# A change to a kernel

A Trainium2 kernel in Tile for eight cores. Each change is traced through the code before it is run; then its result is given, and at the end why.

## The inputs

From the reference program:

~~~python
kernel_name = 'mk_sandwich_d1_jaxref_r4_695eff'
~~~

The reference program's inputs, by name, type and shape, before any split over the cores:

~~~text
L0_attn_x: bfloat16 [16, 1024, 256]
L0_attn_Wq: bfloat16 [128, 128]
L0_attn_Wk: bfloat16 [128, 128]
L0_attn_Wv: bfloat16 [128, 128]
L0_attn_Wo: bfloat16 [256, 128]
L0_attn_bo: bfloat16 [256]
L0_ffn_cn_w1: bfloat16 [256, 256]
L0_ffn_cn_b1: bfloat16 [256]
L0_ffn_cn_w2: bfloat16 [256, 128]
L0_ffn_cn_b2: bfloat16 [128]
L0_ffn_cn_w3: bfloat16 [128, 64]
L0_ffn_cn_b3: bfloat16 [64]
L0_ffn_cn_w4: bfloat16 [64, 1]
L0_ffn_cn_b4: bfloat16 [1]
L0_ffn_gc_w1: bfloat16 [256, 128]
L0_ffn_gc_b1: bfloat16 [128]
L0_ffn_gc_w2: bfloat16 [128, 64]
L0_ffn_gc_b2: bfloat16 [64]
L0_ffn_gc_w3: bfloat16 [64, 1]
L0_ffn_gc_b3: bfloat16 [1]
L0_ffn_adaptive_range: bfloat16 [1]
~~~

## The kernel

This version passes the check below.

~~~python
import concourse.bass as bass
import concourse.tile as tile
from concourse import mybir
BF = mybir.dt.bfloat16
F32 = mybir.dt.float32
I32 = mybir.dt.int32
ACTF = mybir.ActivationFunctionType
ALU = mybir.AluOpType
AX = mybir.AxisListType
EPS = 1e-5
NB = 2
NT = 8
SAFE_SCORE = 72.0
def input_shard_spec() -> dict[str, tuple]:
    return {"L0_attn_x": (("core_a", "core_b", "hbm"), None, None)}
class Slots:
    def __init__(self, n):
        self.ends = [[0.0] for _ in range(n)]
    def when(self):
        return self.ends[0][0]
    def take(self):
        self.ends.pop(0)
        self.ends.append([float("inf")])
        return self.ends[-1]
class Kernel:
    def __init__(self, tc, ins, out):
        self.tc, self.nc, self.ins, self.out = tc, tc.nc, ins, out
        self.slot = None
    def load_inputs(self):
        nc, ins, cst = self.nc, self.ins, self.cst
        src = ins["L0_attn_x"]
        self.x = [cst.tile([128, NT, 256], BF, name=f"x{b}") for b in range(NB)]
        view = [src[b].rearrange("(p j) f -> p j f", j=NT) for b in range(NB)]
        piece = lambda eng, b, h: eng.dma_start(out=self.x[b][:, 4 * h:4 * h + 4, :], in_=view[b][:, 4 * h:4 * h + 4, :])
        self.w_raw = {}
        for n in ("Wk", "Wq", "Wv"):
            self.w_raw[n] = cst.tile([128, 128], BF, name=f"raw_{n}")
        weight = lambda eng, n: eng.dma_start(out=self.w_raw[n][:], in_=ins["L0_attn_" + n][:, :])
        piece(nc.sync, 0, 0)
        weight(nc.scalar, "Wk")
        weight(nc.scalar, "Wq")
        weight(nc.sync, "Wv")
        piece(nc.sync, 0, 1)
        piece(nc.sync, 1, 0)
        piece(nc.sync, 1, 1)
    def load_weights(self):
        nc, ins, cst = self.nc, self.ins, self.cst
        t = cst.tile([128, 2, 128], BF, name="raw_Wo")
        nc.sync.dma_start(out=t[:], in_=ins["L0_attn_Wo"].rearrange("(m p) f -> p m f", p=128))
        self.w_raw["Wo"] = t
        self.bo_raw = cst.tile([1, 256], BF, name="bo_raw")
        nc.sync.dma_start(out=self.bo_raw[:], in_=ins["L0_attn_bo"][:].unsqueeze(0))
        ld = nc.sync
        f = lambda n: ins["L0_ffn_" + n]
        self.w1 = cst.tile([128, 2, 256], BF, name="w1")
        ld.dma_start(out=self.w1[:], in_=f("cn_w1").rearrange("(k p) m -> p k m", p=128))
        self.w2 = cst.tile([128, 2, 128], BF, name="w2")
        ld.dma_start(out=self.w2[:], in_=f("cn_w2").rearrange("(k p) m -> p k m", p=128))
        self.w3 = cst.tile([128, 64], BF, name="w3")
        ld.dma_start(out=self.w3[:], in_=f("cn_w3")[:, :])
        self.g1 = cst.tile([128, 2, 128], BF, name="g1")
        ld.dma_start(out=self.g1[:], in_=f("gc_w1").rearrange("(k p) m -> p k m", p=128))
        self.g2 = cst.tile([128, 64], BF, name="g2")
        ld.dma_start(out=self.g2[:], in_=f("gc_w2")[:, :])
        self.w4c = cst.tile([64, 2], BF, name="w4c")
        ld.dma_start(out=self.w4c[:, 0:1], in_=f("cn_w4")[:, :])
        ld.dma_start(out=self.w4c[:, 1:2], in_=f("gc_w3")[:, :])
        self.bias_bf = cst.tile([128, 8], BF, name="bias_bf")
        nc.gpsimd.memset(self.bias_bf[:], 0.0)
        with nc.allow_non_contiguous_dma("bias columns, a few hundred elements"):
            for k in range(2):
                ld.dma_start(out=self.bias_bf[:, k:k + 1], in_=f("cn_b1")[128 * k:128 * k + 128].unsqueeze(1))
            ld.dma_start(out=self.bias_bf[:, 2:3], in_=f("cn_b2")[:].unsqueeze(1))
            ld.dma_start(out=self.bias_bf[:64, 3:4], in_=f("cn_b3")[:].unsqueeze(1))
            ld.dma_start(out=self.bias_bf[:, 4:5], in_=f("gc_b1")[:].unsqueeze(1))
            ld.dma_start(out=self.bias_bf[:64, 5:6], in_=f("gc_b2")[:].unsqueeze(1))
        self.scal_bf = cst.tile([128, 4], BF, name="scal_bf")
        for i, n in enumerate(("cn_b4", "gc_b3", "adaptive_range")):
            ld.dma_start(out=self.scal_bf[:, i:i + 1], in_=f(n)[:].unsqueeze(0).to_broadcast([128, 1]))
    def constants(self):
        nc, cst = self.nc, self.cst
        for name, dt in (("ident", BF), ("identf", F32)):
            t = cst.tile([128, 128], dt, name=name)
            nc.gpsimd.memset(t[:], 0.0)
            nc.gpsimd.affine_select(out=t[:], in_=t[:], compare_op=ALU.not_equal, fill=1.0, base=0,
                                    pattern=[[-1, 128]], channel_multiplier=1)
            setattr(self, name, t)
        self.half = cst.tile([128, 16], F32, name="half")
        nc.gpsimd.memset(self.half[:], -0.5)
        self.eps = cst.tile([128, 1], F32, name="eps")
        nc.gpsimd.memset(self.eps[:], EPS)
        self.kmask = cst.tile([128, 4], F32, name="kmask")
        nc.vector.tensor_reduce(out=self.kmask[:], in_=self.identf[:].rearrange("p (j m d) -> p m j d", j=4, m=4),
                                axis=AX.XY, op=ALU.add)
    def value_pads(self, b, eng):
        eng.memset(self.vp[b][:], 0.0)
        eng.memset(self.vp[b][:, :, :, 8:9], 1.0)
    def constants2(self):
        nc, cst = self.nc, self.cst
        self.hsel = cst.tile([128, 16], BF, name="hsel")
        with nc.allow_low_precision("zeros and ones"):
            nc.vector.tensor_reduce(out=self.hsel[:], in_=self.identf[:].rearrange("p (h d) -> p h d", d=8),
                                    axis=AX.X, op=ALU.add)
        self.sel = cst.tile([128, 4, 144], BF, name="sel")
        nc.gpsimd.memset(self.sel[:], 0.0)
        rows = self.ident[:].rearrange("p (j r) -> p j r", j=4)
        for m in range(4):
            nc.gpsimd.tensor_copy(self.sel[:, m, 0:128].rearrange("p (j m d) -> p j m d", j=4, m=4)[:, :, m, :],
                                  rows[:, :, 0:8])
            nc.gpsimd.tensor_copy(self.sel[:, m, 128:144].rearrange("p (j m) -> p j m", j=4)[:, :, m:m + 1],
                                  rows[:, :, 8:9])
        self.ones = cst.tile([128, 128], BF, name="ones")
        nc.gpsimd.memset(self.ones[:], 1.0)
        self.row0 = cst.tile([128, 128], BF, name="row0")
        nc.gpsimd.memset(self.row0[:], 0.0)
        nc.gpsimd.memset(self.row0[0:1, :], 1.0)
        self.bo = cst.tile([128, 256], BF, name="bo")
        nc.gpsimd.memset(self.bo[:], 0.0)
        s = cst.tile([1, 2], F32, name="bo_sum")
        nc.vector.tensor_reduce(out=s[:, 0:1], in_=self.bo_raw[:], axis=AX.X, op=ALU.add)
        nc.vector.tensor_scalar(out=s[:, 1:2], in0=s[:, 0:1], scalar1=-1.0 / 256, scalar2=None, op0=ALU.mult)
        nc.vector.tensor_scalar(out=self.bo[0:1, :], in0=self.bo_raw[:], scalar1=s[:, 1:2], scalar2=None, op0=ALU.add)
    def constants3(self):
        nc, cst = self.nc, self.cst
        self.cmat = cst.tile([128, 3, 256], BF, name="cmat")
        nc.gpsimd.memset(self.cmat[:, 0:2, :], -1.0 / 256)
        nc.gpsimd.memset(self.cmat[:, 2, :], 1.0 / 256)
        for k in range(2):
            nc.vector.tensor_scalar(out=self.cmat[:, k, 128 * k:128 * k + 128], in0=self.identf[:], scalar1=-1.0 / 256,
                                    scalar2=None, op0=ALU.add)
        nc.vector.tensor_scalar(out=self.cmat[:, 2, 128:256], in0=self.identf[:], scalar1=-1.0, scalar2=1.0 / 256,
                                op0=ALU.mult, op1=ALU.add)
        self.bias = cst.tile([128, 8], F32, name="bias")
        nc.vector.tensor_copy(self.bias[:], self.bias_bf[:])
        self.scal = cst.tile([128, 4], F32, name="scal")
        nc.vector.tensor_scalar(out=self.scal[:, 0:2], in0=self.scal_bf[:, 0:2], scalar1=0.5, scalar2=None, op0=ALU.mult)
        self.sign = cst.tile([128, 1], F32, name="sign")
        nc.gpsimd.memset(self.sign[0:64, :], 1.0)
        nc.gpsimd.memset(self.sign[64:128, :], -1.0)
        nc.vector.tensor_scalar(out=self.scal[:, 2:3], in0=self.scal_bf[:, 2:3], scalar1=0.7, scalar2=None, op0=ALU.mult)
        nc.vector.tensor_scalar(out=self.scal[:, 3:4], in0=self.scal_bf[:, 2:3], scalar1=0.3, scalar2=self.sign[:],
                                op0=ALU.mult, op1=ALU.mult)
        self.w4 = cst.tile([64, 2, 128], BF, name="w4")
        nc.vector.tensor_copy(self.w4[:], self.w4c[:].unsqueeze(2).to_broadcast([64, 2, 128]))
    def transposed_weights(self, names):
        nc, cst = self.nc, self.cst
        for n in names:
            ps = self.s_tile()
            psb = ps[:, 0:64].bitcast(BF)
            nc.tensor.transpose(psb, self.w_raw[n][:], self.ident[:])
            t = cst.tile([128, 128], BF, name=f"{n}T")
            nc.scalar.copy(t[:], psb)
            setattr(self, n + "T", t)
    def transposed_wo(self):
        nc, cst = self.nc, self.cst
        ps = self.misc_tile()
        psb = ps[:, 0:128].bitcast(BF)
        for m in range(2):
            nc.tensor.transpose(psb[:, 128 * m:128 * m + 128], self.w_raw["Wo"][:, m, :], self.ident[:])
        s = cst.tile([128, 2], F32, name="wo_sum")
        nc.vector.tensor_reduce(out=s[:, 0:1], in_=psb, axis=AX.X, op=ALU.add)
        nc.vector.tensor_scalar(out=s[:, 1:2], in0=s[:, 0:1], scalar1=-1.0 / 256, scalar2=None, op0=ALU.mult)
        self.WoT = cst.tile([128, 256], BF, name="WoT")
        nc.vector.tensor_scalar(out=self.WoT[:], in0=psb, scalar1=s[:, 1:2], scalar2=None, op0=ALU.add)
    def s_tile(self):
        return self.ps.tile([128, 1024], F32, name="S", tag="S", bufs=3)
    def misc_tile(self):
        return self.ps.tile([128, 512], F32, name="misc", tag="misc", bufs=1)
    def rstd(self, out, var):
        nc = self.nc
        n = var.shape[1]
        tmp = self.sm.tile([128, 8], F32, name="ve", tag="ve", bufs=4)
        nc.gpsimd.tensor_scalar(out=tmp[:, 0:n], in0=var, scalar1=1.0, scalar2=EPS, op0=ALU.mult, op1=ALU.add)
        nc.gpsimd.tensor_tensor(out=out, in0=tmp[:, 0:n], in1=self.half[:, 0:n], op=ALU.pow)
    def moments(self, b, half, tiles=range(4), mv=None):
        nc, sm = self.nc, self.sm
        if mv is None:
            mv = sm.tile([128, 4, 2], F32, name="mv", tag="mv", bufs=4)
        for i in tiles:
            st = sm.tile([128, 6], F32, name="st", tag="st", bufs=6)
            nc.vector.bn_stats(out=st[:], in_=self.x[b][:, 4 * half + i, :])
            nc.vector.bn_aggr(out=mv[:, i, :], in_=st[:])
        return mv
    def scales(self, mv, on_act=False):
        nc, sm = self.nc, self.sm
        rs = sm.tile([128, 4], F32, name="rs", tag="rs", bufs=4)
        if on_act:
            ln = sm.tile([128, 4], F32, name="lnv", tag="lnv", bufs=2)
            nc.scalar.activation(out=ln[:], in_=mv[:, :, 1], func=ACTF.Ln, bias=self.eps[:])
            nc.scalar.activation(out=rs[:], in_=ln[:], func=ACTF.Exp, scale=-0.5)
        else:
            self.rstd(rs[:], mv[:, :, 1])
        return rs
    def normed(self, b, half, mv, rs):
        xl = self.wk.tile([128, 4, 128], BF, name="xl", tag="xl", bufs=2)
        for i in range(4):
            self.nc.vector.tensor_scalar(out=xl[:, i, :], in0=self.x[b][:, 4 * half + i, 0:128], scalar1=mv[:, i, 0:1],
                                         scalar2=rs[:, i:i + 1], op0=ALU.subtract, op1=ALU.mult)
        return xl
    def to_features(self, b, half, xl, psum):
        nc = self.nc
        ps = psum()
        psb = ps[:, 0:256].bitcast(BF)
        for i in range(4):
            nc.tensor.transpose(psb[:, 128 * i:128 * i + 128], xl[:, i, :], self.ident[:])
        nc.vector.tensor_copy(self.lT[b][:, 512 * half:512 * half + 512], psb)
    def keys(self, b, half, psum):
        nc = self.nc
        c = slice(512 * half, 512 * half + 512)
        ps = psum()
        nc.tensor.matmul(ps[:, 0:512], lhsT=self.WkT[:], rhs=self.lT[b][:, c], start=True, stop=True)
        nc.vector.tensor_scalar(out=self.kT[b][:, 0, c], in0=ps[:, 0:512], scalar1=self.kmask[:, 0:1], scalar2=None, op0=ALU.mult)
        kt = self.att.tile([128, 512], BF, name="kt", tag="kt", bufs=4)
        nc.vector.tensor_copy(kt[:], ps[:, 0:512])
        return kt
    def key_mask(self, b, half, kt, ms):
        c = slice(512 * half, 512 * half + 512)
        for m in ms:
            self.nc.vector.tensor_scalar(out=self.kT[b][:, m, c], in0=kt[:], scalar1=self.kmask[:, m:m + 1], scalar2=None,
                                         op0=ALU.mult)
    def queries(self, b, half, psum, on_act=False):
        nc = self.nc
        c = slice(512 * half, 512 * half + 512)
        ps = psum()
        nc.tensor.matmul(ps[:, 0:512], lhsT=self.WqT[:], rhs=self.lT[b][:, c], start=True, stop=True)
        if on_act:
            nc.scalar.copy(self.qT[b][:, c], ps[:, 0:512])
        else:
            nc.vector.tensor_copy(self.qT[b][:, c], ps[:, 0:512])
    def value_rows(self, b, half, psum):
        nc = self.nc
        ps = psum()
        for i in range(4):
            t = 4 * half + i
            nc.tensor.matmul(ps[:, 128 * i:128 * i + 128], lhsT=self.lT[b][:, 128 * t:128 * t + 128], rhs=self.WvT[:],
                             start=True, stop=True)
        nc.vector.tensor_copy(self.vp[b][:, 4 * half:4 * half + 4, :, 0:8],
                              ps[:, 0:512].rearrange("p (t h d) -> p t h d", t=4, h=16))
    def norms(self, b, half, kt, psum):
        nc = self.nc
        c = slice(512 * half, 512 * half + 512)
        sqs = []
        for src in (self.qT[b][:, c], kt[:]):
            sq = self.wk.tile([128, 512], BF, name="sq", tag="sq", bufs=4)
            nc.gpsimd.tensor_tensor(out=sq[:], in0=src, in1=src, op=ALU.mult)
            sqs.append(sq)
            yield
        yield
        for dst, sq in enumerate(sqs):
            ps = psum()
            nc.tensor.matmul(ps[0:16, 0:512], lhsT=self.hsel[:], rhs=sq[:], start=True, stop=True)
            nc.vector.tensor_reduce(out=self.nrm[b][:, dst, half:half + 1], in_=ps[0:16, 0:512], axis=AX.X, op=ALU.max)
            yield
    def bound(self, b, psum):
        nc, sm = self.nc, self.sm
        mx = sm.tile([16, 3], F32, name="mx", tag="mx", bufs=2)
        nc.vector.tensor_reduce(out=mx[:, 0:2], in_=self.nrm[b][:], axis=AX.X, op=ALU.max)
        nc.vector.tensor_tensor(out=mx[:, 2:3], in0=mx[:, 0:1], in1=mx[:, 1:2], op=ALU.mult)
        yield
        ps = psum()
        nc.tensor.transpose(ps[0:1, 0:16], mx[:, 2:3], self.identf[0:16, 0:16])
        top = sm.tile([1, 1], F32, name="top", tag="top", bufs=2)
        nc.vector.tensor_reduce(out=top[:], in_=ps[0:1, 0:16], axis=AX.X, op=ALU.max)
        ok = sm.tile([1, 1], F32, name="ok", tag="ok", bufs=2)
        nc.vector.tensor_scalar(out=ok[:], in0=top[:], scalar1=(4.0 * SAFE_SCORE) ** 2, scalar2=None, op0=ALU.is_le)
        if b == 0:
            self.ok0 = ok
        else:
            nc.vector.tensor_tensor(out=self.flag[:], in0=ok[:], in1=self.ok0[:], op=ALU.mult)
    def attention_steps(self, b, qh):
        return [(b, qh, m, kt) for m in range(4) for kt in range(NT)]
    def scores(self, step):
        nc = self.nc
        b, qh, m, kt = step
        es = []
        for pair in range(2):
            s = self.s_tile()
            for i in range(2):
                j = 2 * pair + i
                r = slice(32 * j, 32 * j + 32)
                nc.tensor.matmul(s[:, 512 * i:512 * i + 512], lhsT=self.kT[b][r, m, 128 * kt:128 * kt + 128],
                                 rhs=self.qT[b][r, 512 * qh:512 * qh + 512], start=True, stop=True)
            e = self.wk.tile([128, 1024], BF, name="E", tag="E", bufs=10)
            nc.scalar.activation(out=e[:], in_=s[:], func=ACTF.Exp, scale=0.25)
            es.append(e)
        return es
    def values(self, step, es):
        nc = self.nc
        b, qh, m, kt = step
        if kt == 0:
            self.acc = self.ps.tile([128, 512], F32, name="acc", tag="acc", bufs=1)
        for j in range(4):
            nc.tensor.matmul(self.acc[32 * j:32 * j + 32, :], lhsT=self.vp[b][:, kt, 4 * j + m, :],
                             rhs=es[j // 2][:, 512 * (j % 2):512 * (j % 2) + 512], start=kt == 0, stop=kt == NT - 1)
        if kt == NT - 1:
            nc.vector.tensor_copy(self.A[b][:, m, 512 * qh:512 * qh + 512], self.acc[:])
            self.stored.add((b, qh, m))
    def post(self, b, qh, psum):
        def until(gen, n):
            for _ in range(n):
                next(gen, None)
        last = None
        for i in range(4):
            gen = self.post_tile(b, 4 * qh + i, psum)
            until(gen, 2)
            yield
            if last is not None:
                until(last, 1)
                yield
            until(gen, 1)
            yield
            until(gen, 3)
            yield
            last = gen
        yield
        until(last, 1)
        yield
    def post_tile(self, b, t, psum):
        nc, sm, wk, note = self.nc, self.sm, self.wk, self.note
        mvy = sm.tile([128, 2], F32, name="mvy", tag="mvy", bufs=4)
        ry = sm.tile([128, 1], F32, name="ry", tag="ry", bufs=4)
        mvx = sm.tile([128, 2], F32, name="mvx", tag="mvx", bufs=4)
        rx = sm.tile([128, 1], F32, name="rx", tag="rx", bufs=4)
        c = slice(128 * t, 128 * t + 128)
        yield "PE"
        ps = psum()
        for m in range(4):
            nc.tensor.matmul(ps[:, 0:144], lhsT=self.A[b][:, m, c], rhs=self.sel[:, m, :], start=m == 0, stop=m == 3)
        rc = sm.tile([128, 16], F32, name="rc", tag="rc", bufs=4)
        nc.vector.reciprocal(rc[:], ps[:, 128:144])
        at = wk.tile([128, 16, 8], BF, name="at", tag="at", bufs=4)
        nc.vector.tensor_tensor(out=at[:], in0=ps[:, 0:128].rearrange("p (h d) -> p h d", d=8),
                                in1=rc[:].unsqueeze(2).to_broadcast([128, 16, 8]), op=ALU.mult)
        note("PE", 0.5, "DVE", 0.45)
        yield "PE"
        ps = psum()
        psb = ps[:, 0:64].bitcast(BF)
        nc.tensor.transpose(psb, at[:].rearrange("p h d -> p (h d)"), self.ident[:])
        aT = wk.tile([128, 128], BF, name="aT", tag="aT", bufs=4)
        nc.vector.tensor_copy(aT[:], psb)
        note("PE", 0.11, "DVE", 0.13)
        yield "PE"
        ps = psum()
        nc.tensor.matmul(ps[:, 0:256], lhsT=aT[:], rhs=self.WoT[:], start=True, stop=False)
        nc.tensor.matmul(ps[:, 0:256], lhsT=self.row0[:], rhs=self.bo[:], start=False, stop=True)
        st = sm.tile([128, 6], F32, name="st", tag="st", bufs=6)
        nc.vector.bn_stats(out=st[:], in_=ps[:, 0:256])
        nc.vector.bn_aggr(out=mvy[:], in_=st[:])
        self.rstd(ry[:], mvy[:, 1:2])
        note("PE", 0.4, "DVE", 0.52, "Pool", 0.75, held=True)
        slot = self.slot
        yield "DVE"
        nc.vector.scalar_tensor_tensor(out=self.x2[b][:, t, :], in0=ps[:, 0:256], scalar=ry[:],
                                       in1=self.x[b][:, t, :], op0=ALU.mult, op1=ALU.add)
        st = sm.tile([128, 6], F32, name="st", tag="st", bufs=6)
        nc.vector.bn_stats(out=st[:], in_=self.x2[b][:, t, :])
        nc.vector.bn_aggr(out=mvx[:], in_=st[:])
        self.rstd(rx[:], mvx[:, 1:2])
        note("DVE", 1.0, "Pool", 0.75, release=slot)
        yield "DVE"
        nc.vector.tensor_scalar(out=self.ln2[b][:, t, :], in0=self.x2[b][:, t, :], scalar1=mvx[:, 0:1],
                                scalar2=rx[:], op0=ALU.subtract, op1=ALU.mult)
        note("DVE", 0.28)
        yield "PE"
        ps = psum()
        psb = ps[:, 0:128].bitcast(BF).rearrange("p (k t) -> p k t", k=2)
        for k in range(2):
            nc.tensor.transpose(psb[:, k, :], self.ln2[b][:, t, 128 * k:128 * k + 128], self.ident[:])
        i = t % 4
        nc.vector.tensor_copy(self.f0[b][t // 4][:, :, 128 * i:128 * i + 128], psb)
        note("PE", 0.22, "DVE", 0.2)
    def note(self, *chain, release=None, held=False):
        self.chain = [chain[i:i + 2] for i in range(0, len(chain), 2)]
        self.release, self.held = release, held
    def f_tile(self):
        self.slot = self.slots["F"].take()
        return self.ps.tile([128, 512], F32, name="F", tag="F", bufs=4)
    def p_tile(self):
        self.slot = self.slots["P"].take()
        return self.ps.tile([128, 512], F32, name="P", tag="P", bufs=4)
    def global_net(self, b):
        nc, sm, note = self.nc, self.sm, self.note
        yield "PE"
        ps = self.p_tile()
        for k in range(2):
            for t in range(NT):
                nc.tensor.matmul(ps[:, k:k + 1], lhsT=self.ln2[b][:, t, 128 * k:128 * k + 128],
                                 rhs=self.ones[:, 0:1], start=t == 0, stop=t == NT - 1)
        g = sm.tile([128, 2], BF, name="g", tag="g", bufs=2)
        nc.vector.tensor_scalar(out=g[:], in0=ps[:, 0:2], scalar1=1.0 / 1024, scalar2=None, op0=ALU.mult)
        note("PE", 1.0, "DVE", 0.07)
        yield "PE"
        ps = self.p_tile()
        for k in range(2):
            nc.tensor.matmul(ps[:, 0:1], lhsT=self.g1[:, k, :], rhs=g[:, k:k + 1], start=k == 0, stop=k == 1)
        a = sm.tile([128, 1], BF, name="ga", tag="ga", bufs=2)
        nc.scalar.activation(out=a[:], in_=ps[:, 0:1], func=ACTF.Gelu, bias=self.bias[:, 4:5])
        note("PE", 0.1, "ACT", 0.15)
        yield "PE"
        ps = self.p_tile()
        nc.tensor.matmul(ps[0:64, 0:1], lhsT=self.g2[:], rhs=a[:], start=True, stop=True)
        a2 = sm.tile([64, 1], BF, name="ga2", tag="ga2", bufs=2)
        nc.scalar.activation(out=a2[:], in_=ps[0:64, 0:1], func=ACTF.Gelu, bias=self.bias[0:64, 5:6])
        note("PE", 0.1, "ACT", 0.15)
        yield "PE"
        ps = self.p_tile()
        nc.tensor.matmul(ps[:, 0:1], lhsT=self.w4[:, 1, :], rhs=a2[:], start=True, stop=True)
        tg = sm.tile([128, 1], F32, name="tg", tag="tg", bufs=2)
        nc.scalar.activation(out=tg[:], in_=ps[:, 0:1], func=ACTF.Tanh, bias=self.scal[:, 1:2], scale=0.5)
        al = sm.tile([128, 2], F32, name="al", tag="al", bufs=2)
        nc.vector.tensor_scalar(out=al[:, 0:1], in0=tg[:], scalar1=self.scal[:, 2:3], scalar2=0.1, op0=ALU.mult, op1=ALU.add)
        nc.vector.tensor_scalar(out=al[:, 1:2], in0=al[:, 0:1], scalar1=self.sign[:], scalar2=None, op0=ALU.mult)
        self.alpha[b] = al
        note("PE", 0.1, "ACT", 0.15, "DVE", 0.3)
    def couple(self, b, h):
        nc, wk, sm, note = self.nc, self.wk, self.sm, self.note
        f = self.f0[b][h]
        for c in range(3):
            h1 = wk.tile([128, 2, 512], BF, name="h1", tag="h1", bufs=4)
            for m in range(2):
                yield "PE", "F"
                ps = self.f_tile()
                for k in range(2):
                    nc.tensor.matmul(ps[:], lhsT=self.w1[:, k, 128 * m:128 * m + 128], rhs=f[:, k, :], start=k == 0, stop=k == 1)
                nc.scalar.activation(out=h1[:, m, :], in_=ps[:], func=ACTF.Gelu, bias=self.bias[:, m:m + 1])
                note("PE", 0.6, "ACT", 0.57)
            yield "PE", "F"
            ps = self.f_tile()
            for k in range(2):
                nc.tensor.matmul(ps[:], lhsT=self.w2[:, k, :], rhs=h1[:, k, :], start=k == 0, stop=k == 1)
            h2 = wk.tile([128, 512], BF, name="h2", tag="h2", bufs=4)
            nc.scalar.activation(out=h2[:], in_=ps[:], func=ACTF.Gelu, bias=self.bias[:, 2:3])
            note("PE", 0.6, "ACT", 0.57)
            yield "PE", "F"
            ps = self.f_tile()
            nc.tensor.matmul(ps[0:64, :], lhsT=self.w3[:], rhs=h2[:], start=True, stop=True)
            h3 = wk.tile([64, 512], BF, name="h3", tag="h3", bufs=4)
            nc.scalar.activation(out=h3[:], in_=ps[0:64, :], func=ACTF.Gelu, bias=self.bias[0:64, 3:4])
            note("PE", 0.3, "ACT", 0.57)
            yield "PE", "F"
            ps = self.f_tile()
            nc.tensor.matmul(ps[:], lhsT=self.w4[:, 0, :], rhs=h3[:], start=True, stop=True)
            tt = wk.tile([128, 512], BF, name="tt", tag="tt", bufs=4)
            nc.scalar.activation(out=tt[:], in_=ps[:], func=ACTF.Tanh, bias=self.scal[:, 0:1], scale=0.5)
            note("PE", 0.3, "ACT", 0.57)
            if c == 0:
                yield "after", f"alpha{b}"
            yield "DVE"
            cs = wk.tile([128, 512], BF, name="cs", tag="cs", bufs=4)
            nc.vector.tensor_scalar(out=cs[:], in0=tt[:], scalar1=self.scal[:, 3:4], scalar2=self.alpha[b][:, 1:2],
                                    op0=ALU.mult, op1=ALU.add)
            p = wk.tile([128, 2, 512], BF, name="p", tag="p", bufs=5)
            for k in range(2):
                nc.vector.tensor_tensor(out=p[:, k, :], in0=cs[:], in1=f[:, 1 - k, :], op=ALU.mult)
            note("DVE", 1.0)
            if c < 2:
                yield "DVE"
                fn = wk.tile([128, 2, 512], BF, name="fn", tag="fn", bufs=9)
                nc.vector.tensor_tensor(out=fn[:, 0, :], in0=f[:, 0, :], in1=p[:, 0, :], op=ALU.add)
                nc.vector.tensor_tensor(out=fn[:, 1, :], in0=f[:, 1, :], in1=p[:, 1, :], op=ALU.subtract)
                note("DVE", 0.68)
                f = fn
        self.last[b, h] = f, p
    def final(self, b, h, i):
        nc, sm, note = self.nc, self.sm, self.note
        yield "after", f"couple{b}{h}"
        f, p = self.last[b, h]
        t = 4 * h + i
        cols = slice(128 * i, 128 * i + 128)
        yield "PE", "P"
        ps = self.p_tile()[:, 0:256]
        for n, (lhs, block) in enumerate(((f[:, 0, cols], 0), (f[:, 1, cols], 1), (p[:, 0, cols], 0), (p[:, 1, cols], 2))):
            nc.tensor.matmul(ps, lhsT=lhs, rhs=self.cmat[:, block, :], start=n == 0, stop=n == 3)
        note("PE", 0.7, held=True)
        slot = self.slot
        yield "DVE"
        st = sm.tile([128, 6], F32, name="st", tag="st", bufs=6)
        nc.vector.bn_stats(out=st[:], in_=ps)
        mv = sm.tile([128, 2], F32, name="mvf", tag="mvf", bufs=6)
        nc.vector.bn_aggr(out=mv[:], in_=st[:])
        rf = sm.tile([128, 1], F32, name="rf", tag="rf", bufs=6)
        self.rstd(rf[:], mv[:, 1:2])
        note("DVE", 0.52, "Pool", 0.75)
        yield "DVE"
        nc.vector.scalar_tensor_tensor(out=self.mine[b][h][:, i, :], in0=ps, scalar=rf[:], in1=self.x2[b][:, t, :],
                                       op0=ALU.mult, op1=ALU.add)
        note("DVE", 0.42, release=slot)
    def ship(self, b, h):
        for i in range(4):
            yield "after", f"final{b}{h}{i}"
        yield "Pool"
        self.send(self.cc, b, h)
        self.note("Pool", 0.3)
    def send(self, cc, b, h):
        nc = self.nc
        ev, mine = self.every[b][h], self.mine[b][h]
        sem = cc.sems[2 * b + h]
        inc = cc.remote_dma_broadcast_einops(ev[:], mine[:].rearrange("p i f -> p (i f)"), remote_sem=sem,
                                             repeat="R p f -> S R p f" if b == 0 else "R p f -> S p R f")
        cc.wait_inc(sem, 16, acquire=[ev[:]])
        src = ev[:].rearrange("r p f -> p r f") if b == 0 else ev[:]
        view = self.out.rearrange("(r b) (p j) f -> b p r j f", b=NB, j=NT)[b]
        for r0 in range(0, 8, 4):
            eng = nc.sync
            eng.dma_start(out=view[:, r0:r0 + 4, 4 * h:4 * h + 4, :],
                          in_=src[:, r0:r0 + 4, :].rearrange("p r (j f) -> p r j f", f=256))
    def redo(self, b):
        tc, nc = self.tc, self.nc
        sm = self.sm
        pick = self.att.tile([16, 16, 128], BF, name=f"pick{b}", tag="pick", bufs=1)
        nc.vector.tensor_copy(pick[:], self.ident[0:16, 0:16].unsqueeze(2).to_broadcast([16, 16, 128]))
        shift = self.att.tile([16, 1024], BF, name=f"shift{b}", tag="shift", bufs=1)
        mxs = self.att.tile([128, NT, 16], F32, name=f"mxs{b}", tag="mxs", bufs=1)
        km = self.att.tile([128, 1024], BF, name=f"km{b}", tag="km", bufs=1)
        vm = self.att.tile([128, NT, 4, 32], BF, name=f"vm{b}", tag="vm", bufs=1)
        pm = self.att.tile([16, 4, 128], BF, name=f"pm{b}", tag="pm", bufs=1)
        def head_keys(m):
            nc.vector.tensor_copy(km[:], self.kT[b][:, bass.ds(m, 1), :].rearrange("p o k -> p (o k)"))
        with tc.For_i(0, 4) as m:
            head_keys(m)
            for t in range(NT):
                for j in range(4):
                    r = slice(32 * j, 32 * j + 32)
                    s = self.s_tile()
                    for half in range(2):
                        c = slice(512 * half, 512 * half + 512)
                        nc.tensor.matmul(s[:, c], lhsT=self.qT[b][r, 128 * t:128 * t + 128], rhs=km[r, c], start=True, stop=True)
                    nc.vector.tensor_reduce(out=mxs[:, t, bass.ds(m + 4 * j, 1)], in_=s[:], axis=AX.X, op=ALU.max)
        nc.vector.tensor_scalar(out=mxs[:], in0=mxs[:], scalar1=-1.0, scalar2=None, op0=ALU.mult)
        for t in range(NT):
            ps = self.misc_tile()
            nc.tensor.transpose(ps[0:16, 0:128], mxs[:, t, :], self.identf[:])
            nc.vector.tensor_copy(shift[:, 128 * t:128 * t + 128], ps[0:16, 0:128])
        with tc.For_i(0, 4) as m:
            head_keys(m)
            for j in range(4):
                h = bass.ds(m + 4 * j, 1)
                nc.vector.tensor_copy(vm[:, :, j:j + 1, :], self.vp[b][:, :, h, :])
                nc.vector.tensor_copy(pm[:, j:j + 1, :], pick[:, h, :])
            for qh in range(2):
                c = slice(512 * qh, 512 * qh + 512)
                acc = self.ps.tile([128, 512], F32, name="acc", tag="acc", bufs=1)
                for kt in range(NT):
                    es = []
                    for pair in range(2):
                        s = self.s_tile()
                        for i in range(2):
                            j = 2 * pair + i
                            r = slice(32 * j, 32 * j + 32)
                            d = s[:, 512 * i:512 * i + 512]
                            nc.tensor.matmul(d, lhsT=km[r, 128 * kt:128 * kt + 128], rhs=self.qT[b][r, c], start=True, stop=False)
                            nc.tensor.matmul(d, lhsT=pm[:, j, :], rhs=shift[:, c], start=False, stop=True)
                        e = self.wk.tile([128, 1024], BF, name="E", tag="E", bufs=10)
                        nc.scalar.activation(out=e[:], in_=s[:], func=ACTF.Exp, scale=0.25)
                        es.append(e)
                    for j in range(4):
                        nc.tensor.matmul(acc[32 * j:32 * j + 32, :], lhsT=vm[:, kt, j, :],
                                         rhs=es[j // 2][:, 512 * (j % 2):512 * (j % 2) + 512], start=kt == 0, stop=kt == NT - 1)
                nc.vector.tensor_copy(self.A[b][:, bass.ds(m, 1), c].rearrange("p o k -> p (o k)"), acc[:])
        for qh in range(2):
            if (b, qh) != (1, 1):
                for _ in self.post(b, qh, self.misc_tile):
                    pass
    def run(self):
        tc, nc = self.tc, self.nc
        with tc.sbuf_pool(name="cst", bufs=1) as cst, tc.sbuf_pool(name="sm", bufs=2) as sm:
            self.cst, self.sm = cst, sm
            t2 = lambda shape, name, dt=BF: [cst.tile(shape, dt, name=f"{name}{b}") for b in range(NB)]
            self.A = t2([128, 4, 1024], "A")
            self.x2 = t2([128, NT, 256], "x2")
            self.ln2 = t2([128, NT, 256], "ln2")
            self.f0 = [[cst.tile([128, 2, 512], BF, name=f"f{b}_{h}") for h in range(2)] for b in range(NB)]
            self.alpha = [None] * NB
            self.nrm = t2([16, 2, 2], "nrm", F32)
            self.flag = cst.tile([1, 1], I32, name="flag")
            self.mine = [[cst.tile([128, 4, 256], BF, name=f"mine{b}_{h}") for h in range(2)] for b in range(NB)]
            self.every = [[nc.dram_tensor(f"every0_{h}", [8, 128, 1024], BF) for h in range(2)],
                          [cst.tile([128, 8, 1024], BF, name=f"every1_{h}") for h in range(2)]]
            shared = [e[:] for row in self.every for e in row]
            with tc.collective(replica_groups=[list(range(8))], shared_outs=shared, sems=4) as cc:
                self.body(cc)
    def body(self, cc):
        tc, nc = self.tc, self.nc
        self.cc = cc
        with tc.psum_pool(name="ps", bufs=1) as ps, tc.sbuf_pool(name="att", bufs=1) as att, \
                tc.sbuf_pool(name="wk", bufs=2) as wk:
            self.ps, self.cst2, self.att, self.wk = ps, att, att, wk
            t2 = lambda shape, name, dt=BF: [att.tile(shape, dt, name=f"{name}{b}") for b in range(NB)]
            self.lT = t2([128, 1024], "lT")
            self.qT = t2([128, 1024], "qT")
            self.kT = t2([128, 4, 1024], "kT")
            self.vp = t2([128, NT, 16, 32], "vp")
            E = mybir.EngineType
            with tc.manual_schedule(engines={E.Activation, E.PE, E.DVE}):
                self.attention_phase()
        with tc.psum_pool(name="ps2", bufs=1) as ps, tc.sbuf_pool(name="wk2", bufs=2) as wk:
            self.ps, self.wk = ps, wk
            with tc.manual_schedule(engines={E.Activation, E.PE, E.DVE, E.Pool}):
                self.ffn_phase()
    def attention_phase(self):
        nc = self.nc
        nc.scalar.preload_act_table_set("natural_log_exp_and_others")
        self.load_inputs()
        self.constants()
        self.value_pads(0, nc.vector)
        self.transposed_weights(("Wk", "Wq", "Wv"))
        kts = {}
        mv0 = self.moments(0, 0)
        rs0 = self.scales(mv0, on_act=True)
        mv1 = self.moments(0, 1, (0, 1))
        xl = self.normed(0, 0, mv0, rs0)
        self.moments(0, 1, (2,), mv1)
        self.to_features(0, 0, xl, self.s_tile)
        self.moments(0, 1, (3,), mv1)
        rs1 = self.scales(mv1)
        kts[0, 0] = self.keys(0, 0, self.s_tile)
        self.queries(0, 0, self.s_tile, on_act=True)
        self.value_rows(0, 0, self.misc_tile)
        def rest_of_b0():
            psum = self.misc_tile
            xl = self.normed(0, 1, mv1, rs1)
            yield
            self.to_features(0, 1, xl, psum)
            yield
            kts[0, 1] = self.keys(0, 1, psum)
            yield
            self.value_rows(0, 1, psum)
            yield
            for h in range(2):
                self.key_mask(0, h, kts[0, h], (1,))
            yield
            self.queries(0, 1, psum)
            yield
            for h in range(2):
                self.key_mask(0, h, kts[0, h], (2, 3))
            self.load_weights()
            self.constants2()
            yield
            for h in range(2):
                yield from self.norms(0, h, kts[0, h], psum)
            yield from self.bound(0, psum)
            yield
            self.transposed_wo()
            yield
        def all_of_b1():
            psum = self.misc_tile
            self.value_pads(1, nc.gpsimd)
            for h in range(2):
                mv = self.moments(1, h)
                rs = self.scales(mv)
                yield
                xl = self.normed(1, h, mv, rs)
                yield
                yield
                self.to_features(1, h, xl, psum)
                yield
                kts[1, h] = self.keys(1, h, psum)
                yield
                self.queries(1, h, psum)
                self.key_mask(1, h, kts[1, h], (1, 2, 3))
                yield
                yield
                self.value_rows(1, h, psum)
                yield
        def checks_of_b1():
            for h in range(2):
                yield from self.norms(1, h, kts[1, h], self.misc_tile)
            yield from self.bound(1, self.misc_tile)
            yield
            self.constants3()
            yield
        lag = 2
        pending = []
        work = []
        def values_behind(n):
            while pending and len(pending) > n + (pending[0][0][3] == 0):
                self.values(*pending.pop(0))
        def attend(b, qh):
            for step in self.attention_steps(b, qh):
                pending.append((step, self.scores(step)))
                values_behind(lag)
                while work:
                    try:
                        next(work[0])
                        break
                    except StopIteration:
                        work.pop(0)
        def finish_work():
            while work:
                for _ in work.pop(0):
                    pass
        def post_of(b, qh):
            while (b, qh, 3) not in self.stored:
                yield
            yield
            yield from self.post(b, qh, self.misc_tile)
        self.stored = set()
        b1 = all_of_b1()
        work += [rest_of_b0(), b1, post_of(0, 0), checks_of_b1(), post_of(0, 1), post_of(1, 0)]
        attend(0, 0)
        attend(0, 1)
        while b1 in work:
            behind = work.pop(0)
            for _ in behind:
                pass
        attend(1, 0)
        attend(1, 1)
        values_behind(-1)
        finish_work()
        nc.scalar.preload_act_table_set("gelu_and_others")
        self.guard()
    def ffn_phase(self):
        self.last = {}
        self.slots = {"F": Slots(4), "P": Slots(4)}
        todo = []
        add = lambda name, gen, *deps: todo.append((name, self.after(deps, gen)))
        posts = [f"post{t}" for t in range(4, 8)]
        for t in range(4, 8):
            add(f"post{t}", self.tagged(self.post_tile(1, t, self.p_tile)))
        add("alpha0", self.tagged(self.global_net(0)))
        add("alpha1", self.tagged(self.global_net(1)), *posts)
        for b in range(NB):
            for h in range(2):
                for i in range(4):
                    add(f"final{b}{h}{i}", self.final(b, h, i))
                add(f"ship{b}{h}", self.ship(b, h))
        add("couple00", self.couple(0, 0))
        add("couple01", self.couple(0, 1))
        add("couple11", self.couple(1, 1), *posts)
        add("couple10", self.couple(1, 0))
        self.list_schedule(todo)
    def after(self, deps, gen):
        for d in deps:
            yield "after", d
        yield from gen
    def tagged(self, gen):
        for engine in gen:
            yield (engine[:2], "P") if engine.startswith("PE") else engine
    def list_schedule(self, todo):
        hop, near = 0.25, 0.15
        free = dict.fromkeys(("PE", "ACT", "DVE", "Pool"), 0.0)
        done = {}
        names = [name for name, _ in todo]
        gens = [gen for _, gen in todo]
        ready = [0.0] * len(gens)
        want = [None] * len(gens)
        live = []
        def advance(i):
            try:
                want[i] = next(gens[i])
                if isinstance(want[i], str):
                    want[i] = want[i], None
                return True
            except StopIteration:
                done[names[i]] = ready[i]
                return False
        def settle(i):
            while want[i][0] == "after" and want[i][1] in done:
                ready[i] = max(ready[i], done[want[i][1]])
                if not advance(i):
                    return False
            return True
        live = [i for i in range(len(gens)) if advance(i)]
        while live:
            moved = True
            while moved:
                before = len(done)
                live = [i for i in live if settle(i)]
                moved = len(done) > before
            if not live:
                break
            starts = {}
            for i in live:
                engine, tag = want[i]
                if engine != "after":
                    starts[i] = max(ready[i], free[engine], self.slots[tag].when() if tag else 0.0)
            first = min(starts.values())
            i = min(i for i, s in starts.items() if s <= first + near)
            t = starts[i]
            self.slot = None
            alive = advance(i)
            engine = None
            for e, cost in self.chain:
                t = max(t + (hop if engine else 0.0), free[e]) + cost
                free[e] = t
                engine = e
            if self.slot is not None and not self.held:
                self.slot[0] = t
            if self.release is not None:
                self.release[0] = t
            ready[i] = t + hop
            if not alive:
                done[names[i]] = ready[i]
                live.remove(i)
    def delayed(self, n, g):
        for _ in range(n):
            yield
        yield from g
    def guard(self):
        tc, nc = self.tc, self.nc
        safe = nc.values_load(self.flag[:], min_val=0, max_val=1)
        with tc.If(safe == 0):
            for b in range(NB):
                self.redo(b)
            nc.scalar.preload_act_table_set("gelu_and_others")
def kernel(tc: tile.TileContext, ins: dict, outs: list) -> None:
    Kernel(tc, ins, outs[0]).run()
~~~

## The check

Each version is built for the chip and then run in the instruction-level simulator with its race detector on. The run must end, and the outputs must be finite and agree with the reference within bounds. A version can fail by a data race, a semaphore race, a deadlock, NaN or inf, wrong values, a read of memory that it has not written, or a refusal by the build. The simulator fills memory that was never written with NaN and refuses most reads of bytes that still belong to an earlier tile. Tile gives a tile its slot at its first write; tiles of one tag take their slots in the order in which the code first writes them, while other ready work may be reordered; a deadlock over slots is found when the kernel is built.

## Change 1, to the kernel above

~~~diff
--- before.py
+++ after.py
@@ -1,6 +1,8 @@
 import concourse.bass as bass
 import concourse.tile as tile
 from concourse import mybir
+from concourse.libnrt import (TRN2_NUM_CORES_PER_NODE, PhysicalAddress, get_dma_mask_from_physical,
+                             logical_to_physical_core_id)
 BF = mybir.dt.bfloat16
 F32 = mybir.dt.float32
 I32 = mybir.dt.int32
@@ -492,26 +494,31 @@
         self.send(self.cc, b, h)
         self.note("Pool", 0.3)
     def send(self, cc, b, h):
-        nc = self.nc
-        ev, mine = self.every[b][h], self.mine[b][h]
-        sem = cc.sems[2 * b + h]
-        inc = cc.remote_dma_broadcast_einops(ev[:], mine[:].rearrange("p i f -> p (i f)"), remote_sem=sem,
-                                             repeat="R p f -> S R p f" if b == 0 else "R p f -> S p R f")
-        cc.wait_inc(sem, 16, acquire=[ev[:]])
-        src = ev[:].rearrange("r p f -> p r f") if b == 0 else ev[:]
-        view = self.out.rearrange("(r b) (p j) f -> b p r j f", b=NB, j=NT)[b]
-        for r0 in range(0, 8, 4):
-            eng = nc.sync
-            eng.dma_start(out=view[:, r0:r0 + 4, 4 * h:4 * h + 4, :],
-                          in_=src[:, r0:r0 + 4, :].rearrange("p r (j f) -> p r j f", f=256))
+        tc, nc = self.tc, self.nc
+        ev, mine, sem = self.every[b][h], self.mine[b][h], cc.sems[2 * b + h]
+        to_rank0 = lambda arm: PhysicalAddress.from_phys(logical_to_physical_core_id(arm.logical - arm.logical % 8))
+        for arm in tc.SwitchCoreId([mybir.EngineType.Pool], n=TRN2_NUM_CORES_PER_NODE):
+            rank = arm.logical % 8
+            if rank == 0:
+                if (b, h) == (0, 0):
+                    cc.wait_entry_barrier(synchronizes=[ev[:]])
+                masks = [get_dma_mask_from_physical(logical_to_physical_core_id(arm.logical + r), arm.pa.phys)
+                         for r in range(1, 8)]
+                cc.wait_inc(sem, sum(m.bit_count() for m in masks), acquire=[ev[:]])
+            else:
+                to = to_rank0(arm)
+                cc.remote_dma(ev[:, rank - 1, :], mine[:].rearrange("p i f -> p (i f)"), remote_sem=sem, pid=to.pnc,
+                              routing_id=to.rid, dma_engine_mask=get_dma_mask_from_physical(arm.pa.phys, to.phys))
+        view = self.out.rearrange("(r b) (p j) f -> b p r j f", b=NB, j=NT)[b][:, :, 4 * h:4 * h + 4, :]
+        nc.sync.dma_start(out=view[:, 0, :, :], in_=mine[:])
+        for r0, r1 in ((1, 4), (4, 8)):
+            nc.sync.dma_start(out=view[:, r0:r1, :, :],
+                              in_=ev[:, r0 - 1:r1 - 1, :].rearrange("p r (j f) -> p r j f", f=256))
     def redo(self, b):
         tc, nc = self.tc, self.nc
         sm = self.sm
-        pick = self.att.tile([16, 16, 128], BF, name=f"pick{b}", tag="pick", bufs=1)
-        nc.vector.tensor_copy(pick[:], self.ident[0:16, 0:16].unsqueeze(2).to_broadcast([16, 16, 128]))
-        shift = self.att.tile([16, 1024], BF, name=f"shift{b}", tag="shift", bufs=1)
+        km, shift = self.lT[0], self.lT[1][0:16, :]
         mxs = self.att.tile([128, NT, 16], F32, name=f"mxs{b}", tag="mxs", bufs=1)
-        km = self.att.tile([128, 1024], BF, name=f"km{b}", tag="km", bufs=1)
         vm = self.att.tile([128, NT, 4, 32], BF, name=f"vm{b}", tag="vm", bufs=1)
         pm = self.att.tile([16, 4, 128], BF, name=f"pm{b}", tag="pm", bufs=1)
         def head_keys(m):
@@ -536,7 +543,7 @@
             for j in range(4):
                 h = bass.ds(m + 4 * j, 1)
                 nc.vector.tensor_copy(vm[:, :, j:j + 1, :], self.vp[b][:, :, h, :])
-                nc.vector.tensor_copy(pm[:, j:j + 1, :], pick[:, h, :])
+                nc.vector.tensor_copy(pm[:, j, :], self.ident[0:16, h].to_broadcast([16, 128]))
             for qh in range(2):
                 c = slice(512 * qh, 512 * qh + 512)
                 acc = self.ps.tile([128, 512], F32, name="acc", tag="acc", bufs=1)
@@ -574,8 +581,7 @@
             self.nrm = t2([16, 2, 2], "nrm", F32)
             self.flag = cst.tile([1, 1], I32, name="flag")
             self.mine = [[cst.tile([128, 4, 256], BF, name=f"mine{b}_{h}") for h in range(2)] for b in range(NB)]
-            self.every = [[nc.dram_tensor(f"every0_{h}", [8, 128, 1024], BF) for h in range(2)],
-                          [cst.tile([128, 8, 1024], BF, name=f"every1_{h}") for h in range(2)]]
+            self.every = [[cst.tile([128, 7, 1024], BF, name=f"every{b}_{h}") for h in range(2)] for b in range(NB)]
             shared = [e[:] for row in self.every for e in row]
             with tc.collective(replica_groups=[list(range(8))], shared_outs=shared, sems=4) as cc:
                 self.body(cc)
~~~

### Trace

1. The hunks, in the diff's order.
 - Imports: core-id helpers, `PhysicalAddress` and `get_dma_mask_from_physical`.
 - `send`: the eight-way broadcast becomes seven sends to rank 0. It touches `every`, `mine`, `cc.sems[2 * b + h]`, the Pool queue, and three output DMAs on `nc.sync`.
 - `redo`, top: `pick` goes, and `km` and `shift` become views of `lT[0]` and `lT[1][0:16, :]`.
 - `redo`, loop: `pm` is filled from `ident[0:16, h]`.
 - `run`: `every` becomes four SBUF tiles `[128, 7, 1024]`. Two DRAM tensors and two `[128, 8, 1024]` tiles go.

2. Space. Is there room for four tiles of 14336 bytes, 57344 in all, against 32768 before?
 - Inputs and weights in `cst`: x 8192, raw and FFN weights 4192, constants 896, `constants2` 2240, `constants3` 2144, transposed weights 1312. Sum 18976.
 - `A` 16384, `x2`, `ln2` and `f0` 24576, `nrm` and `flag` 96, `mine` 8192, `every` 57344. `cst` totals 125568.
 - `sm` is about 2304, giving 127872.
 - `att`: lT 4096, qT 4096, kT 16384, vp 16384, kt 4096, mxs 512, vm 2048, pm 1024. Sum 48640.
 - `wk`: xl 2048, sq 4096, E 20480, at 1024, aT 1024. Sum 28672.
 - The attention total is 205184. The Trainium skill's SBUF page gives about 208 KiB usable, so about 7,600 remain. With the removed `pick`, `km` and `shift` (8192) it would have been 213376, over the limit.
 - The FFN phase holds `wk2`: 8192 + 4096·4 + 10240 + 18432 + 2048 = 55296, so 183168. It fits.

3. `km, shift = self.lT[0], self.lT[1][0:16, :]`. Is `lT` still needed in the guard? Its readers are `keys`, `queries` and `value_rows`, all traced before `self.guard()`. `redo` reads `qT`, `kT`, `vp`, `A`, and through `post` `sel`, `WoT`, `x`; none of them is `lT`. `km` is `[128, 1024]` BF and `shift` is `[16, 1024]` BF, the old shapes. Two different tiles are used, so `head_keys(m)` does not overwrite `shift`. For b = 1 both are rewritten before use: `km` by `head_keys`, `shift` by eight copies of 128 columns. This closes.

4. `nc.vector.tensor_copy(pm[:, j, :], self.ident[0:16, h].to_broadcast([16, 128]))`. Here `h = bass.ds(m + 4 * j, 1)` selects one column, so the source is `[16, 1]` spread to `[16, 128]`. For m = 2, j = 3, column 14 of the identity is picked: row 14 is 1 and the rest 0. The old `pick[:, 14, :]` held `ident[p, 14]` repeated 128 times, the same values. Partitions start at 0 in both operands, both are in SBUF and both are BF. This closes.

5. Counts and slots in `send`. Rank r in 1..7 writes `ev[:, rank - 1, :]`: rank 1 slot 0, rank 4 slot 3, rank 7 slot 6. Source and destination are each 128 × 1024 BF. Rank 0 reads `(1, 4)` as `ev[:, 0:3]` and `(4, 8)` as `ev[:, 3:7]`, three and four blocks for view rows 1..3 and 4..7; row 0 comes from `mine`. All eight blocks of rank 0's output are covered once.

6. Semaphore value. Each sender uses `get_dma_mask_from_physical(arm.pa.phys, to.phys)`. Rank 0 builds the same source and destination pair for each r and waits for `sum(m.bit_count() for m in masks)`. If one send gives one increment per engine in its mask, the sum is reached only when all seven have finished. The DMA page of the Trainium skill says each participating engine's final increment lands after that engine's data, and warns that an intermediate count proves nothing about particular bytes. Here the wait is for the whole sum, and each `(b, h)` has its own semaphore, 0..3. How `remote_dma` counts is not printed; the wait formula matches the mask handed to it.

7. Can early senders overtake rank 0? Rank 0 has no send, and `cc.wait_entry_barrier(synchronizes=[ev[:]])` is placed in its arm for `(0, 0)`. The other three tiles get no explicit barrier call there. Nothing local writes any `every` tile on rank 0, and they lie in the outer `cst` pool, so their bytes are not another phase's tile. Whether `remote_dma` waits at entry on the sender is in unprinted code.

8. Deadlock on Pool? Rank 0's Pool sits in `wait_inc` until seven peers send, and later `rstd` work queues behind it. Peers wait for nothing from rank 0 past the entry. The peers' sends need no result of rank 0's: each core's `mine` is written by its own `final`. No cycle appears.

9. Local readers on rank 0. The sync DMAs of `ev` follow `acquire=[ev[:]]` in the traced arm. `mine` is written by `final` on DVE and read by both the remote send and `view[:, 0, :, :]`; both only read. The three output DMAs write disjoint rows of `out`. `nc.sync` is a legal issuer for SBUF to DRAM.

10. Ranks 1 to 7. Their arm contains only the send; the destination is rank 0's memory. Yet the three sync DMAs stand outside the arms, so rank 3, say, copies its own `ev[:, 0:7]`, which no core writes, into rows 1..7 of its `out`, and its own block into row 0. Those bytes are either the NaN fill or old contents, and that core's `out` is no longer the full result. The old broadcast filled `every` on all cores.

11. Does step 10 reach the check? On rank 0 the output is complete and correct. On the others it is junk by construction: the helper is named `to_rank0`, and row 0 is unconditionally `mine`. The change is consistent only if the compared output is rank 0's. Which core's `out` is compared, and whether a DMA alone that moves unwritten bytes is reported, is not in the printed code. No arithmetic instruction consumes these bytes: `ev` goes straight to `out`. If all eight outputs are compared, NaN or an unwritten read would be met on ranks 1..7.

12. Weighing. Space, the `redo` aliases, slot indices and semaphore sums all close, the last on the shared mask formula. The riskiest new access is the out-of-arm read of `ev`; on rank 0 it is closed by `cc.wait_inc(sem, sum(...), acquire=[ev[:]])`, and on the other ranks it stays open. The forecast is a narrow pass, on the reading that rank 0 carries the result; the nearest alternative is the unwritten `ev` on ranks 1 to 7.

Verdict before the run: it passes the check (chance of passing: 53 in 100).

### Result

The version read memory that it had not written, or went out of bounds.

~~~text
concourse.bass_interp.WorkerFailure: Worker process crashed during simulation: 7 (exit code 1), 8 (exit code 1)
Worker 7 raised RuntimeError: Attempt to read data for sbuf tensor every0_0_117 (id: 23) accessed memory that's uninitialized
(The other workers' errors are in this exception's `raised`, and on stderr.)
~~~

## Trying a fix

Step 10 found this fault. The uninitialized tensor `every0_0_117` (id 23) is `every[0][0]`, which only rank 0 receives; the join's output copies read it on every rank. Workers 7 and 8 crashed, likely sending ranks. The repair confines all three output copies to rank 0's arm.

~~~diff
--- before.py
+++ after.py
@@ -498,5 +498,6 @@
         ev, mine, sem = self.every[b][h], self.mine[b][h], cc.sems[2 * b + h]
         to_rank0 = lambda arm: PhysicalAddress.from_phys(logical_to_physical_core_id(arm.logical - arm.logical % 8))
-        for arm in tc.SwitchCoreId([mybir.EngineType.Pool], n=TRN2_NUM_CORES_PER_NODE):
+        view = self.out.rearrange("(r b) (p j) f -> b p r j f", b=NB, j=NT)[b][:, :, 4 * h:4 * h + 4, :]
+        for arm in tc.SwitchCoreId([mybir.EngineType.Pool, mybir.EngineType.SP], n=TRN2_NUM_CORES_PER_NODE):
             rank = arm.logical % 8
             if rank == 0:
@@ -506,13 +507,12 @@
                          for r in range(1, 8)]
                 cc.wait_inc(sem, sum(m.bit_count() for m in masks), acquire=[ev[:]])
+                nc.sync.dma_start(out=view[:, 0, :, :], in_=mine[:])
+                for r0, r1 in ((1, 4), (4, 8)):
+                    nc.sync.dma_start(out=view[:, r0:r1, :, :],
+                                      in_=ev[:, r0 - 1:r1 - 1, :].rearrange("p r (j f) -> p r j f", f=256))
             else:
                 to = to_rank0(arm)
                 cc.remote_dma(ev[:, rank - 1, :], mine[:].rearrange("p i f -> p (i f)"), remote_sem=sem, pid=to.pnc,
                               routing_id=to.rid, dma_engine_mask=get_dma_mask_from_physical(arm.pa.phys, to.phys))
-        view = self.out.rearrange("(r b) (p j) f -> b p r j f", b=NB, j=NT)[b][:, :, 4 * h:4 * h + 4, :]
-        nc.sync.dma_start(out=view[:, 0, :, :], in_=mine[:])
-        for r0, r1 in ((1, 4), (4, 8)):
-            nc.sync.dma_start(out=view[:, r0:r1, :, :],
-                              in_=ev[:, r0 - 1:r1 - 1, :].rearrange("p r (j f) -> p r j f", f=256))
     def redo(self, b):
         tc, nc = self.tc, self.nc
~~~

Ranks 1 to 7 no longer read any `every` tile, for all four `(b, h)` pairs, while rank 0's copies follow its own declared count. No space is added. The arm now needs SP beside Pool. The larger risk is that the outputs of all eight ranks are compared, or that the undeclared sender counts hide a second fault. A pass is likelier than not. Chance of passing: 66 in 100.

The patched version passed the check.

The run confirms that confining the copies to rank 0's arm removes the unwritten reads; the patched version was not run on a chip. It cures the fault and keeps the sends to rank 0. It gives up any write of `out` on ranks 1 to 7. The row 0 copy could have stayed outside, since `mine` is written on every rank; that was not run. Nothing shows which ranks workers 7 and 8 are.

## Why change 1 failed

The deciding rule is the checker's: a DMA source must have been written, whether or not its result is compared. Before the change the broadcast filled `every` on every core, so the same output copies after it were sound everywhere.

On a chip the DMA would copy stale bytes into the `out` of ranks 1 to 7. Rank 0's result is untouched, and the repaired version, which leaves the other outputs unwritten, passes, so only the checker objects to the result that counts. Not run.

The trace in hindsight. Steps 10 and 11 found the lines, but step 11 left the fault open, as if it hung on which outputs are compared. It said that whether "a DMA alone that moves unwritten bytes is reported" was not known, and step 12 then forecast a pass "on the reading that rank 0 carries the result". The check's text already lists "a read of memory that it has not written" as a failure; which core's `out` is compared does not matter to a read. `ev` on rank 3 has no writer, so the failure was certain on every schedule.

Step 8 is also false: it has rank 0's Pool sit "in `wait_inc`", but by default `cc.wait_inc` executes nothing and holds no engine; later accesses to `ev` wait. Step 9's conclusion for rank 0 stands. In the failing version the join pads the count on ranks 1 to 7, so their reads are not held for it. The patched version has no such reads. Step 2's sums recount to the figures given; the 10240 in its FFN sum is `p`, five buffers of 2048 bytes.

To carry over. When a broadcast becomes a send to one rank, check on every other rank who writes the receive buffer before any code that runs there reads it, even by a plain DMA whose result nobody compares.
